# A change to a kernel

A Trainium2 kernel in Tile for eight cores. Each change is traced through the code before it is run; then its result is given, and at the end why.

## The inputs

From the reference program:

~~~python
kernel_name = 'mk_prb_d1_jaxref_r8_a4b6ab'
~~~

The reference program's inputs, by name, type and shape, before any split over the cores:

~~~text
L0_attn_hidden_states: bfloat16 [4, 256, 256]
L0_attn_w_qkv: bfloat16 [256, 8192]
L0_attn_w_z: bfloat16 [256, 4096]
L0_attn_w_b: bfloat16 [256, 32]
L0_attn_w_a: bfloat16 [256, 32]
L0_attn_w_out: bfloat16 [4096, 256]
L0_attn_conv_w: bfloat16 [8192, 4]
L0_attn_dt_bias: bfloat16 [32]
L0_attn_A_log: bfloat16 [32]
L0_attn_norm_weight: bfloat16 [128]
L0_ffn_router_w: bfloat16 [256, 8]
L0_ffn_w1: bfloat16 [8, 256, 1024]
L0_ffn_w2: bfloat16 [8, 512, 256]
L0_ffn_w_gate: bfloat16 [256, 1024]
L0_ffn_w_up: bfloat16 [256, 1024]
L0_ffn_w_down: bfloat16 [1024, 256]
~~~

## The kernel

This version passes the check below. Parts that the changes do not touch are left out, as marked.

~~~python
import numpy as np
import ml_dtypes
import concourse.bass as bass
import concourse.tile as tile
from concourse import mybir
A = mybir.AluOpType
AF = mybir.ActivationFunctionType
BF = mybir.dt.bfloat16
F32 = mybir.dt.float32
CORES = ("core_a", "core_b", "hbm")
def input_shard_spec():
    return {
        "L0_attn_w_z": (None, CORES),
        "L0_attn_w_b": (None, CORES),
        "L0_attn_w_a": (None, CORES),
        "L0_attn_w_out": (CORES, None),
        "L0_attn_dt_bias": (CORES,),
        "L0_attn_A_log": (CORES,),
        "L0_ffn_w1": (CORES, None, None),
        "L0_ffn_w2": (CORES, None, None),
        "L0_ffn_w_gate": (None, CORES),
        "L0_ffn_w_up": (None, CORES),
        "L0_ffn_w_down": (CORES, None),
    }
def bc(ap, axis, n):
    shape = list(ap.shape)
    shape[axis] = n
    return ap.broadcast_to(shape)
def _consts():
# ... lines 30 to 40 left out
    return np.concatenate([ident, sl, u, np.tile(neg, (1, 4)), nstr, ic, bdn], axis=1).astype(ml_dtypes.bfloat16)
def kernel(tc: tile.TileContext, ins: dict, outs: list) -> None:
    nc = tc.nc
    V, S, P, T = nc.vector, nc.scalar, nc.gpsimd, nc.tensor
# ... lines 45 to 48 left out
    cdram = nc.inline_tensor(_consts(), name="cmasks")
    low_np = (np.arange(8)[None, :] < np.arange(8)[:, None]).astype(ml_dtypes.bfloat16)
    lowdram = nc.inline_tensor(np.ascontiguousarray(low_np), name="lowmask")
    with tc.sbuf_pool(name="sb", bufs=1) as sb, tc.sbuf_pool(name="wk", bufs=2) as wk, \
            tc.psum_pool(name="pa", bufs=2) as pap, tc.psum_pool(name="pg", bufs=6) as pgp:
        def pa(dtype=F32):
            return pap.tile([128, 512 if dtype == F32 else 1024], dtype, name="pa", tag="pa")
        def pg(dtype=F32):
            return pgp.tile([128, 512 if dtype == F32 else 1024], dtype, name="pg", tag="pg")
        def evac(e, out, in_):
            (S.copy if e else V.tensor_copy)(out=out, in_=in_)
        early = []
        def expln(**kw):
            early.append(S.activation(**kw).ins)
        def silu(out, in_):
            ins_ = S.activation(out=out, in_=in_, func=AF.Silu).ins
            for e in early:
                tc.add_manual_dep(ins_, e.name, mybir.DependencyInfo(mybir.DependencyClass.NoSync, mybir.DependencyReason.DATA), reason="table order")
        def evacn(e, out, in_):
            if e:
                S.activation(out=out, in_=in_, func=AF.Copy, scale=-1.0)
            else:
                V.tensor_scalar(out=out, in0=in_, scalar1=-1.0, scalar2=None, op0=A.mult)
        kt = lambda ap: ap.rearrange("(k p) c -> p k c", p=128)
        xs = sb.tile([128, 8, 256], BF, name="xs", tag="xs")
# ... lines 74 to 76 left out
        cm = sb.tile([128, 3 * 128 + 512 + 256], BF, name="cm")
        nc.scalar.dma_start(out=cm[:], in_=cdram[:, :])
        ident, SL, U = cm[:, 0:128], cm[:, 128:256], cm[:, 256:384]
        NEG4, NSTR, IC, BDN = cm[:, 384:896], cm[:, 896:1024], cm[:, 1024:1088], cm[:, 1088:1152]
        wsm = sb.tile([128, 2, 17], BF, name="wsm")
        dtA = sb.tile([128, 2, 4], BF, name="dtA")
        P.dma_start(out=dtA[:, 0, :], in_=bc(g("attn_dt_bias")[:].rearrange("(o c) -> o c", o=1), 0, 128))
        P.dma_start(out=dtA[:, 1, :], in_=bc(g("attn_A_log")[:].rearrange("(o c) -> o c", o=1), 0, 128))
# ... lines 85 to 88 left out
        wqk = sb.tile([128, 2, 2, 256], BF, name="wqk")
        wv_ = sb.tile([128, 2, 512], BF, name="wv_")
        cw = sb.tile([128, 8, 4], BF, name="cw")
# ... lines 92 to 97 left out
        lowm = sb.tile([128, 8], BF, name="lowm")
# ... lines 99 to 101 left out
        wz = sb.tile([128, 2, 512], BF, name="wz")
        nc.sync.dma_start(out=wz[:], in_=kt(g("attn_w_z")[:, :]))
        w1 = sb.tile([128, 2, 1024], BF, name="w1")
        nc.sync.dma_start(out=w1[:], in_=g("ffn_w1")[0, :, :].rearrange("(k p) c -> p k c", p=128))
        wga, wup = sb.tile([128, 2, 128], BF, name="wga"), sb.tile([128, 2, 128], BF, name="wup")
        nc.sync.dma_start(out=wga[:], in_=kt(g("ffn_w_gate")[:, :]))
        nc.sync.dma_start(out=wup[:], in_=kt(g("ffn_w_up")[:, :]))
        w2 = sb.tile([128, 4, 256], BF, name="w2")
        nc.sync.dma_start(out=w2[:], in_=g("ffn_w2")[0, :, :].rearrange("(k p) c -> p k c", p=128))
        wdn = sb.tile([128, 256], BF, name="wdn")
        nc.sync.dma_start(out=wdn[:], in_=g("ffn_w_down")[:, :])
        wo = sb.tile([128, 4, 256], BF, name="wo")
        nc.sync.dma_start(out=wo[:], in_=kt(g("attn_w_out")[:, :]))
        nw = sb.tile([128, 1], BF, name="nw")
        nc.sync.dma_start(out=nw[:], in_=g("attn_norm_weight")[:].rearrange("(p o) -> p o", o=1))
        xo = sb.tile([128, 256], BF, name="xo")
        nc.sync.dma_start(out=xo[:], in_=x_in[:, :, :].rearrange("b s d -> (b s) d")[bass.ds(pid * 128, 128), :])
        S.preload_act_table_set("natural_log_exp_and_others")
        ones = sb.tile([128, 128], BF, name="ones")
        V.memset(ones[:], 1.0)
        mhalf = sb.tile([128, 16], F32, name="mhalf")
        V.memset(mhalf[:], -0.5)
        phalf = sb.tile([128, 16], F32, name="phalf")
        V.memset(phalf[:], 0.5)
        mx = sb.tile([128, 8, 4, 260], BF, name="mx")
        V.memset(mx[:, :, :, 0:4], 0.0)
        TTF = [sb.tile([128, 4, 4, 128], BF, name=f"TTF{c}") for c in range(2)]
        st = sb.tile([128, 8, 6], F32, name="st")
        mv = sb.tile([128, 8, 2], F32, name="mv")
        rstd = sb.tile([128, 8], F32, name="rstd")
        nmr = sb.tile([128, 8], F32, name="nmr")
        epsc = sb.tile([128, 1], F32, name="epsc")
        V.memset(epsc[:], 1e-5)
        xn = sb.tile([128, 8, 256], BF, name="xn", tag="xn")
        xrT = sb.tile([128, 2, 1024], BF, name="xrT", tag="xrT")
        xnT = sb.tile([128, 2, 1024], BF, name="xnT")
        for hf in range(2):
            hs = slice(4 * hf, 4 * hf + 4)
            for t in range(4 * hf, 4 * hf + 4):
                V.bn_stats(out=st[:, t, :], in_=xs[:, t, :])
                V.bn_aggr(out=mv[:, t, :], in_=st[:, t, :])
            expln(out=rstd[:, hs], in_=mv[:, hs, 1], func=AF.Ln, bias=epsc[:])
            expln(out=rstd[:, hs], in_=rstd[:, hs], func=AF.Exp, scale=-0.5)
            V.scalar_tensor_tensor(out=nmr[:, hs], in0=mv[:, hs, 0], scalar=-1.0, in1=rstd[:, hs], op0=A.mult, op1=A.mult)
            for t in range(4 * hf, 4 * hf + 4):
                V.tensor_scalar(out=xn[:, t, :], in0=xs[:, t, :], scalar1=rstd[:, t:t + 1], scalar2=nmr[:, t:t + 1], op0=A.mult, op1=A.add)
            for k in range(2):
                pt = pg(BF)
                for t in range(4):
                    T.transpose(pt[:, t * 128:(t + 1) * 128], xn[:, hf * 4 + t, k * 128:(k + 1) * 128], ident)
                evac(k, xnT[:, k, hf * 512:(hf + 1) * 512], pt[:, 0:512])
        for hf in range(2):
            for k in range(2):
                pt = pg(BF)
                for t in range(4):
                    T.transpose(pt[:, t * 128:(t + 1) * 128], xs[:, hf * 4 + t, k * 128:(k + 1) * 128], ident)
# ... lines 158 to 163 left out
        for k in range(2):
            T.matmul(cs_ps[:, 0:17], lhsT=ones[:], rhs=wsm[:, k, :], start=(k == 0), stop=(k == 1))
        cs = sb.tile([128, 17], F32, name="cs")
        V.tensor_copy(out=cs[:], in_=cs_ps[:, 0:17])
        pj = sb.tile([128, 8, 17], F32, name="pj")
        pj2 = sb.tile([128, 8, 17], F32, name="pj2")
        b8 = lambda ap, n: bc(ap.unsqueeze(2), 2, n)
        V.tensor_tensor(out=pj[:], in0=ps[:, 0:136].rearrange("p (t c) -> p t c", c=17), in1=b8(rstd[:], 17), op=A.mult)
        V.tensor_tensor(out=pj2[:], in0=b8(nmr[:], 17), in1=bc(cs[:].unsqueeze(1), 1, 8), op=A.mult)
        V.tensor_tensor(out=pj[:], in0=pj[:], in1=pj2[:], op=A.add)
        def proj(ct, mk=pg, flip=0):
            w = lambda k: wqk[:, k, ct // 2, (ct % 2) * 128:(ct % 2) * 128 + 128] if ct < 4 else wv_[:, k, (ct - 4) * 128:(ct - 3) * 128]
            for hf in range(2):
                pp = mk()
                for k in range(2):
                    T.matmul(pp[:], lhsT=w(k), rhs=xnT[:, k, hf * 512:(hf + 1) * 512], start=(k == 0), stop=(k == 1))
                evac((hf + flip) % 2, mx[:, ct, 2 * hf:2 * hf + 2, 4:260], pp[:].rearrange("p (b t) -> p b t", b=2))
        dg = sb.tile([128, 8, 4, 64], BF, name="dg")
        for c in range(8):
            P.tensor_tensor(out=dg[:, c, :, :], in0=bc(IC.unsqueeze(1), 1, 4), in1=bc(cw[:, c, :].unsqueeze(2), 2, 64), op=A.mult)
        for ct in (0, 2, 1, 3):
            proj(ct)
        ab = sb.tile([128, 2, 8, 4], F32, name="ab")
        aa = sb.tile([128, 8, 4], F32, name="aa")
        gg = sb.tile([128, 8, 4], F32, name="gg")
        g16 = sb.tile([128, 8, 4], BF, name="g16")
        beta = sb.tile([128, 8, 4], F32, name="beta")
        lnb = sb.tile([128, 8, 4], F32, name="lnb")
        eA = sb.tile([128, 4], F32, name="eA")
        h8 = lambda ap: bc(ap.unsqueeze(1), 1, 8)
        expln(out=eA[:], in_=dtA[:, 1, :], func=AF.Exp)
        V.tensor_tensor(out=aa[:], in0=pj[:, :, 9:13], in1=h8(dtA[:, 0, :]), op=A.add)
        V.scalar_tensor_tensor(out=ab[:, 0], in0=aa[:], scalar=-1.0, in1=aa[:], op0=A.mult, op1=A.max)
        V.tensor_scalar(out=ab[:, 1], in0=pj[:, :, 13:17], scalar1=-80.0, scalar2=None, op0=A.max)
        expln(out=ab[:], in_=ab[:], func=AF.Exp, scale=-1.0)
        V.tensor_scalar(out=beta[:], in0=ab[:, 1], scalar1=1.0, scalar2=None, op0=A.add)
        expln(out=ab[:], in_=ab[:], func=AF.Ln, bias=1.0)
        V.scalar_tensor_tensor(out=gg[:], in0=aa[:], scalar=0.0, in1=ab[:, 0], op0=A.max, op1=A.add)
        V.scalar_tensor_tensor(out=gg[:], in0=gg[:], scalar=-1.0, in1=h8(eA[:]), op0=A.mult, op1=A.mult)
        V.tensor_scalar(out=lnb[:], in0=ab[:, 1], scalar1=-1.0, scalar2=None, op0=A.mult)
        V.tensor_copy(out=g16[:], in_=gg[:])
        V.reciprocal(out=beta[:], in_=beta[:])
        E = sb.tile([128, 8, 4, 128], BF, name="E")
        NA = sb.tile([128, 8, 4, 128], BF, name="NA")
        EB = sb.tile([128, 8, 4, 64], BF, name="EB")
        E21 = sb.tile([128, 4, 2, 4, 128], BF, name="E21")
        LO, HI = slice(0, 64), slice(64, 128)
        hv2 = (LO, HI)
        def decay(b):
            gU = wk.tile([128, 2, 4, 128], BF, name="gU", tag="gU")
            for c in range(2):
                t = 2 * b + c
                for h in range(4):
                    V.tensor_scalar(out=gU[:, c, h, :], in0=U, scalar1=gg[:, t, h:h + 1], scalar2=None, op0=A.mult)
                sg = pg()
                T.matmul(sg[:], lhsT=ident, rhs=NEG4, start=True, stop=False)
                T.matmul(sg[:], lhsT=SL, rhs=gU[:, c].rearrange("p h i -> p (h i)"), start=False, stop=True)
                if t % 4 != 3:
                    for h in range(4):
                        expln(out=E[:, t, h, :], in_=sg[:, h * 128:(h + 1) * 128], func=AF.Exp, bias=lnb[:, t, h:h + 1])
                else:
                    e0 = wk.tile([128, 4, 128], BF, name="e0", tag="e0")
                    expln(out=e0[:], in_=sg[:].rearrange("p (h i) -> p h i", h=4), func=AF.Exp)
                    for h in range(4):
                        V.tensor_scalar(out=E[:, t, h, :], in0=e0[:, h, :], scalar1=beta[:, t, h:h + 1], scalar2=None, op0=A.mult)
                for hv in hv2:
                    P.tensor_tensor(out=EB[hv, t, :, :], in0=E[hv, t, :, hv], in1=bc(BDN[hv, :].unsqueeze(1), 1, 4), op=A.mult)
            sg = pg()
            T.matmul(sg[:].rearrange("p (h i) -> p h i", h=4), lhsT=SL, rhs=bc(g16[:, 2 * b, :].unsqueeze(2), 2, 128), start=True, stop=False)
            T.matmul(sg[:], lhsT=ones[:], rhs=gU[:, 1].rearrange("p h i -> p (h i)"), start=False, stop=True)
            e0 = wk.tile([128, 4, 128], BF, name="e0", tag="e0")
            expln(out=e0[:], in_=sg[:].rearrange("p (h i) -> p h i", h=4), func=AF.Exp)
            for h in range(4):
                V.tensor_scalar(out=E21[:, b, 0, h, :], in0=e0[:, h, :], scalar1=beta[:, 2 * b, h:h + 1], scalar2=None, op0=A.mult)
        for b in range(4):
            decay(b)
        rw = sb.tile([128, 8], F32, name="rw")
        m8 = sb.tile([128, 8, 8], F32, name="m8")
        for t in range(8):
            V.max(out=m8[:, t, :], in_=pj[:, t, 0:8])
        d2 = sb.tile([128, 8, 2], F32, name="d2")
        V.tensor_tensor(out=d2[:, :, 0], in0=m8[:, :, 1], in1=m8[:, :, 0], op=A.subtract)
        V.tensor_tensor(out=d2[:, :, 1], in0=pj[:, :, 8], in1=m8[:, :, 0], op=A.subtract)
        expln(out=d2[:], in_=d2[:], func=AF.Exp)
        KQ = sb.tile([128, 2, 2, 2, 512], BF, name="KQ")
        sq = sb.tile([128, 2, 2, 2, 512], BF, name="sq", tag="sq")
        for kh in range(2):
            for kq in range(2):
                ct = (1 - kq) * 2 + kh
                pc = [pg(), pg()]
                for j in range(4):
                    for a in range(2):
# ... lines 256 to 270 left out
        ssq = sb.tile([128, 4, 2, 2, 2], F32, name="ssq")
        for th in range(2):
            V.tensor_scalar(out=ssq[:, 2 * th:2 * th + 2].rearrange("p b c k q -> p (b c k q)"), in0=pss[th][:, 0:16], scalar1=1e-6, scalar2=None, op0=A.add)
        rk2 = sb.tile([128, 4, 2, 2], F32, name="rk2")
        V.reciprocal(out=rk2[:], in_=ssq[:, :, :, :, 0])
        rki = sb.tile([128, 4, 2, 2], F32, name="rki")
        P.tensor_tensor(out=rki[:], in0=ssq[:, :, :, :, 0], in1=phalf[:].rearrange("p (b c k) -> p b c k", b=4, c=2), op=A.pow)
        rqc = sb.tile([128, 4, 2, 2], F32, name="rqc")
        G1 = sb.tile([128, 4, 2, 2, 256], BF, name="G1")
        G2 = sb.tile([128, 4, 2, 2, 128], BF, name="G2")
        XTA = [sb.tile([128, 4, 2, 2, 64], BF, name=f"XTA{c}") for c in range(2)]
        def gscale(e, out, in_, sc):
            if e:
                S.activation(out=out, in_=in_, func=AF.Copy, scale=sc)
            else:
                V.tensor_scalar(out=out, in0=in_, scalar1=sc, scalar2=None, op0=A.mult)
        def gram(bl, c):
            n = 256 if c == 0 else 128
            G = G1 if c == 0 else G2
            o = bl * 256 + c * 128
            for kh in range(2):
                pp = [pg(), pg()]
                pv = [p_[:, 0:2 * n].rearrange("p (q t) -> p q t", q=2) for p_ in pp]
                for a in range(2):
                    for th in range(2):
                        T.matmul(pv[th], lhsT=KQ[hv2[th], kh, 0, a, o:o + 128], rhs=KQ[hv2[th], kh, :, a, o:o + n], start=(a == 0), stop=(a == 1), tile_position=(64 * th, 0))
                for th in range(2):
                    b = 2 * th + bl
                    gscale((kh + th) % 2, G[:, b, kh], pv[th], rk2[:, b, c, kh:kh + 1])
            for b in (bl, bl + 2):
                t = 2 * b + c
                for hv in hv2:
                    V.tensor_tensor(out=XTA[c][hv, b], in0=bc(G[hv, b, :, 0:1, hv], 2, 2), in1=EB[hv, t].rearrange("p (s m) j -> p s m j", s=2), op=A.mult)
        km = lambda ap: ap.rearrange("p (k m) i -> p k m i", k=2)
        def np_(t):
            b, c = t // 2, t % 2
            for q, dst in ((0, NA), (1, E)):
                src = G1[:, b, :, q, 0:128] if c == 0 else G2[:, b, :, q, :]
                V.tensor_tensor(out=km(dst[:, t]), in0=bc(src.unsqueeze(2), 2, 2), in1=km(E[:, t]), op=A.mult)
        def np21(b):
            for q in (1, 0):
                V.tensor_tensor(out=km(E21[:, b, q]), in0=bc(G1[:, b, :, q:q + 1, 128:256], 2, 2), in1=km(E21[:, b, 0]), op=A.mult)
        for bl in range(2):
            gram(bl, 0)
        vv = sb.tile([128, 8, 4, 128], BF, name="vv")
        vs = vv
        zs = sb.tile([128, 8, 512], BF, name="zs")
        act = sb.tile([128, 5, 1024], BF, name="act")
        mo = sb.tile([128, 8, 256], BF, name="mo")
        def vconv(b):
            pc = [pa(), pa()]
            for c in range(2):
                for h in range(4):
                    o = (c * 4 + h) * 64
                    for j in range(4):
                        for a in range(2):
                            T.matmul(pc[a][:, o:o + 64], lhsT=mx[hv2[a], 4 + h, b, c * 128 + 1 + j:c * 128 + 129 + j], rhs=dg[hv2[a], 4 + h, j, :], start=(j == 0), stop=(j == 3), tile_position=(64 * a, 0))
            for a in range(2):
                silu(out=vv[:, 2 * b:2 * b + 2, :, 64 * a:64 * a + 64], in_=pc[a][:].rearrange("p (c h x) -> p c h x", c=2, h=4))
            for t in (2 * b, 2 * b + 1):
                for kh in range(2):
                    V.tensor_scalar(out=vs[:, t, 2 * kh:2 * kh + 2, :], in0=vv[:, t, 2 * kh:2 * kh + 2, :], scalar1=rki[:, t // 2, t % 2, kh:kh + 1], scalar2=None, op0=A.mult)
        def zproj(t):
            pz = pa()
            for k in range(2):
                T.matmul(pz[:], lhsT=xnT[:, k, t * 128:(t + 1) * 128], rhs=wz[:, k, :], start=(k == 0), stop=(k == 1))
            silu(out=zs[:, t, :], in_=pz[:])
        def glu(i, hf):
            tk = slice(hf * 512, hf * 512 + 512)
            pgt = pa()
            for k in range(2):
                lw = w1[:, k, i * 128:(i + 1) * 128] if i < 4 else wga[:, k, :]
                T.matmul(pgt[:], lhsT=lw, rhs=xnT[:, k, tk], start=(k == 0), stop=(k == 1))
            sgl = wk.tile([128, 512], BF, name="sgl", tag="sgl")
            silu(out=sgl[:], in_=pgt[:])
            pu = pa()
            for k in range(2):
                lw = w1[:, k, 512 + i * 128:512 + (i + 1) * 128] if i < 4 else wup[:, k, :]
                T.matmul(pu[:], lhsT=lw, rhs=xnT[:, k, tk], start=(k == 0), stop=(k == 1))
            V.tensor_tensor(out=act[:, i, tk], in0=pu[:], in1=sgl[:], op=A.mult)
        def route():
            rt1 = sb.tile([128, 8, 8], F32, name="rt1")
            rt2 = sb.tile([128, 8, 8], F32, name="rt2")
            own = bc(pj[:, :, 8:9], 2, 8)
            V.tensor_tensor(out=rt1[:], in0=pj[:, :, 0:8], in1=own, op=A.is_equal)
            V.tensor_tensor(out=rt1[:], in0=rt1[:], in1=h8(lowm[:]), op=A.mult)
            V.tensor_tensor(out=rt2[:], in0=pj[:, :, 0:8], in1=own, op=A.is_gt)
            V.tensor_tensor(out=rt1[:], in0=rt1[:], in1=rt2[:], op=A.add)
            rank = sb.tile([128, 8], F32, name="rank")
            V.tensor_reduce(out=rank[:], in_=rt1[:], axis=mybir.AxisListType.X, op=A.add)
            den = sb.tile([128, 8], F32, name="den")
            V.tensor_scalar(out=den[:], in0=d2[:, :, 0], scalar1=1.0, scalar2=None, op0=A.add)
            V.reciprocal(out=den[:], in_=den[:])
            V.scalar_tensor_tensor(out=rw[:], in0=rank[:], scalar=1.5, in1=d2[:, :, 1], op0=A.is_lt, op1=A.mult)
            V.tensor_tensor(out=rw[:], in0=rw[:], in1=den[:], op=A.mult)
        def moe_out(t):
            pe_ = pa()
            tk = slice(t * 128, (t + 1) * 128)
            for i in range(4):
                T.matmul(pe_[:, 0:256], lhsT=act[:, i, tk], rhs=w2[:, i, :], start=(i == 0), stop=(i == 3))
            gscale(t % 2, mo[:, t, :], pe_[:, 0:256], rw[:, t:t + 1])
        wos = sb.tile([128, 4, 256], BF, name="wos")
        nwf = sb.tile([128, 1], F32, name="nwf")
        def prep():
            V.tensor_scalar(out=rqc[:], in0=ssq[:, :, :, :, 1], scalar1=1.28e-4, scalar2=None, op0=A.mult)
            V.tensor_copy(out=nwf[:], in_=nw[:])
            P.tensor_scalar(out=wos[:], in0=wo[:], scalar1=nwf[:, 0:1], scalar2=None, op0=A.mult)
            for c in range(2):
                P.memset(TTF[c][HI, :, :, 0:64], 0.0)
        def lv0(c, p, st_):
            B0 = st_["B0"]
            for r in range(2):
                ps_ = pg()
                pv = ps_[:].rearrange("p (b m x) -> p b m x", b=2, m=2)
                for bi in range(2):
                    b = p + 2 * bi
                    for i in range(2):
                        tp = (64 * r, 64 * i)
                        T.matmul(pv[hv2[i], bi, :, 0:64], lhsT=IC[hv2[r], :], rhs=XTA[c][hv2[r], b, i, :, :], start=True, stop=True, tile_position=tp)
                        for m in range(2):
                            T.matmul(pv[hv2[i], bi, m, 64:128], lhsT=XTA[c][hv2[r], b, i, m, :], rhs=IC[hv2[r], :], start=True, stop=True, tile_position=tp)
                evac(r, B0[:, p::2, r], pv)
        def lv1(c, b, st_):
            B0, A1 = st_["B0"], st_["A1"]
            for r in range(2):
                ps_ = pg()
                pv = ps_[:, 0:384].rearrange("p (m x) -> p m x", m=2)
                for i in range(2):
                    tp = (64 * r, 64 * i)
                    T.matmul(pv[hv2[i], :, 64:128], lhsT=IC[hv2[r], :], rhs=B0[hv2[r], b, i, :, 0:64], start=True, stop=True, tile_position=tp, skip_group_check=True)
                    T.matmul(pv[hv2[i], :, 64:128], lhsT=IC[hv2[r], :], rhs=bc(IC[hv2[r], :].unsqueeze(1), 1, 2), start=False, stop=True, tile_position=tp, skip_group_check=True)
                    for m in range(2):
                        Xb, XTb = B0[hv2[r], b, i, m, 64:128], B0[hv2[r], b, i, m, 0:64]
                        T.matmul(pv[hv2[i], m, 0:64], lhsT=Xb, rhs=XTb, start=True, stop=True, tile_position=tp, skip_group_check=True)
                        T.matmul(pv[hv2[i], m, 128:192], lhsT=XTb, rhs=Xb, start=True, stop=True, tile_position=tp, skip_group_check=True)
                evac(r, A1[:, b, r], pv)
        def lvg(c, b, src, dst):
            for r in range(2):
                ps_ = pg()
                pv = ps_[:, 0:384].rearrange("p (m x) -> p m x", m=2)
                for i in range(2):
                    tp = (64 * r, 64 * i)
                    for m in range(2):
                        s_ = src[hv2[r], b, i, m, :]
                        T.matmul(pv[hv2[i], m, 0:128], lhsT=s_[:, 128:192], rhs=s_[:, 0:128], start=True, stop=True, tile_position=tp, skip_group_check=True)
                        T.matmul(pv[hv2[i], m, 128:192], lhsT=s_[:, 0:64], rhs=s_[:, 128:192], start=True, stop=True, tile_position=tp, skip_group_check=True)
                    T.matmul(pv[hv2[i], :, 64:128], lhsT=IC[hv2[r], :], rhs=src[hv2[r], b, i, :, 64:128], start=False, stop=True, tile_position=tp, skip_group_check=True)
                evac((r + b) % 2, dst[:, b, r], pv)
        def lv4(c, p, st_):
            A3, B4 = st_["A3"], st_["B4"]
            for r in range(2):
                ps_ = pg()
                pv = ps_[:].rearrange("p (b m x) -> p b m x", b=2, m=2)
                for bi in range(2):
                    b = p + 2 * bi
                    for i in range(2):
                        tp = (64 * r, 64 * i)
                        for m in range(2):
                            s_ = A3[hv2[r], b, i, m, :]
                            T.matmul(pv[hv2[i], bi, m, 0:64], lhsT=s_[:, 128:192], rhs=s_[:, 64:128], start=True, stop=True, tile_position=tp, skip_group_check=True)
                            T.matmul(pv[hv2[i], bi, m, 64:128], lhsT=s_[:, 0:64], rhs=s_[:, 128:192], start=True, stop=True, tile_position=tp, skip_group_check=True)
                        T.matmul(pv[hv2[i], bi, :, 0:64], lhsT=IC[hv2[r], :], rhs=A3[hv2[r], b, i, :, 64:128], start=False, stop=True, tile_position=tp, skip_group_check=True)
                        T.matmul(pv[hv2[i], bi, :, 64:128], lhsT=IC[hv2[r], :], rhs=bc(IC[hv2[r], :].unsqueeze(1), 1, 2), start=False, stop=True, tile_position=tp, skip_group_check=True)
                evac(r, B4[:, p::2, r], pv)
        def lv5(c, p, st_):
            B4, TS = st_["B4"], st_["TS"]
            for r in range(2):
                ps_ = pg()
                pv = ps_[:].rearrange("p (b m x) -> p b m x", b=2, m=2)
                for bi in range(2):
                    b = p + 2 * bi
                    for i in range(2):
                        tp = (64 * r, 64 * i)
                        for m in range(2):
                            tt, xi = B4[hv2[r], b, i, m, 0:64], B4[hv2[r], b, i, m, 64:128]
                            T.matmul(pv[hv2[i], bi, m, 0:64], lhsT=xi, rhs=tt, start=True, stop=True, tile_position=tp)
                            T.matmul(pv[hv2[i], bi, m, 64:128], lhsT=tt, rhs=xi, start=True, stop=True, tile_position=tp)
                bs, hs = slice(p, 4, 2), slice(2 * r, 2 * r + 2)
                evac(r, TS[:, bs, hs, :], pv[:, :, :, 64:128])
                evac(r, TTF[c][LO, bs, hs, 0:64], pv[LO, :, :, 0:64])
                evac(r, TTF[c][HI, bs, hs, 64:128], pv[HI, :, :, 0:64])
        def mrg1(c, p, st_):
            TS, W = st_["TS"], st_["W"]
            bs = slice(p, 4, 2)
            for a in range(2):
                r0, r1 = slice(64 * a, 64 * a + 32), slice(64 * a + 32, 64 * a + 64)
                ps_ = pg()
                pv = ps_[:, 0:256].rearrange("p (b h x) -> p b h x", b=2, h=4)
                for bi in range(2):
                    for h in range(4):
                        b = p + 2 * bi
                        T.matmul(pv[r1, bi, h, :], lhsT=NA[r0, 2 * b + c, h, r1], rhs=TS[r0, b, h, 0:32], start=True, stop=True, tile_position=(64 * a, 64 * a + 32))
                evacn(a, W[r1, bs], pv[r1])
        def mrg2(c, p, st_):
            TS, W = st_["TS"], st_["W"]
# ... lines 466 to 482 left out
        def mrg3(c, p, st_):
            TS, W6 = st_["TS"], st_["W6"]
            ps_ = pg()
            pv = ps_[:].rearrange("p (b h x) -> p b h x", b=2, h=4)
            for bi in range(2):
                for h in range(4):
                    b = p + 2 * bi
                    T.matmul(pv[HI, bi, h, :], lhsT=NA[LO, 2 * b + c, h, HI], rhs=TS[LO, b, h, :], start=True, stop=True, tile_position=(0, 64))
            evacn(p, W6[HI, p::2], pv[HI])
        def mrg4(c, p, st_):
            W6 = st_["W6"]
            ps_ = pg()
            pv = ps_[:].rearrange("p (b h x) -> p b h x", b=2, h=4)
            for bi in range(2):
                for h in range(4):
                    b = p + 2 * bi
                    T.matmul(pv[LO, bi, h, :], lhsT=W6[HI, b, h, :], rhs=TTF[c][HI, b, h, HI], start=True, stop=True, tile_position=(64, 0))
            evac(1 - p, TTF[c][LO, p::2, :, HI], pv[LO])
        def wave_tiles(c):
            mk = lambda n, sh: sb.tile([128, 4] + sh, BF, name=f"{n}_{c}", tag="sq" if n == "A1" else n)
            return {"B0": mk("B0", [2, 2, 128]), "A1": mk("A1", [2, 2, 192]), "B2": mk("B2", [2, 2, 192]), "A3": mk("A3", [2, 2, 192]),
                    "B4": mk("B4", [2, 2, 128]), "TS": mk("TS", [4, 64]), "W": mk("W", [4, 32]), "W6": mk("W6", [4, 64])}
        def levels(c, st_):
            for p in range(2):
                lv0(c, p, st_)
            for b in (0, 2, 1, 3):
                lv1(c, b, st_)
            for b in (0, 2, 1, 3):
                lvg(c, b, st_["A1"], st_["B2"])
            for b in (0, 2, 1, 3):
                lvg(c, b, st_["B2"], st_["A3"])
            for f in (lv4, lv5):
                for p in range(2):
                    f(c, p, st_)
        def merges(c, st_):
            for f in (mrg1, mrg2, mrg3, mrg4):
                for p in range(2):
                    f(c, p, st_)
        part = sb.tile([128, 8, 256], BF, name="part", tag="xrT")
        Y = sb.tile([128, 8, 4, 128], BF, name="Y")
        R1 = sb.tile([128, 4, 4, 128], BF, name="R1")
        po_, rr_, og_ = {}, {}, {}
        def ysolve(t, mk):
            b, c = t // 2, t % 2
            py = mk()
            rhs = vs[:, t] if c == 0 else R1[:, b]
            for h in range(4):
                T.matmul(py[:, h * 128:(h + 1) * 128], lhsT=TTF[c][:, b, h, :], rhs=rhs[:, h, :], start=True, stop=True)
            evac(b % 2, Y[:, t].rearrange("p h c -> p (h c)"), py[:])
        def cross(b, mk):
            px = mk()
            for h in range(4):
                T.matmul(px[:, h * 128:(h + 1) * 128], lhsT=E21[:, b, 0, h, :], rhs=Y[:, 2 * b, h, :], start=True, stop=True)
            V.tensor_tensor(out=R1[:, b].rearrange("p h c -> p (h c)"), in0=vs[:, 2 * b + 1].rearrange("p h c -> p (h c)"), in1=px[:], op=A.subtract)
        def ocalc(t, mk):
            b, c = t // 2, t % 2
            po = mk()
            po_[t] = po
            for h in range(4):
                hs = slice(h * 128, (h + 1) * 128)
                T.matmul(po[:, hs], lhsT=E[:, t, h, :], rhs=Y[:, t, h, :], start=True, stop=(c == 0))
                if c == 1:
                    T.matmul(po[:, hs], lhsT=E21[:, b, 1, h, :], rhs=Y[:, 2 * b, h, :], start=False, stop=True)
            ss = wk.tile([128, 4], F32, name="ss", tag="ss", bufs=4)
            junk = wk.tile([128, 128], BF, name="junk", tag="junk")
            for h in range(4):
                S.activation(out=junk[:], in_=po[:, h * 128:(h + 1) * 128], func=AF.Square, accum_out=ss[:, h:h + 1])
            rr = wk.tile([128, 2, 2], F32, name="rr", tag="rr", bufs=4)
            V.scalar_tensor_tensor(out=rr[:], in0=ss[:].rearrange("p (k h) -> p k h", k=2), scalar=1.0 / 128, in1=bc(rqc[:, b, c, :].unsqueeze(2), 2, 2), op0=A.mult, op1=A.add)
            r = wk.tile([128, 4], F32, name="r", tag="r", bufs=4)
            P.tensor_tensor(out=r[:], in0=rr[:].rearrange("p k h -> p (k h)"), in1=mhalf[:, 0:4], op=A.pow)
            rr_[t] = r
        def ogate(t):
            og = zs[:, t, :]
            for h in range(4):
                hs = slice(h * 128, (h + 1) * 128)
                V.scalar_tensor_tensor(out=og[:, hs], in0=po_[t][:, hs], scalar=rr_[t][:, h:h + 1], in1=zs[:, t, hs], op0=A.mult, op1=A.mult)
            og_[t] = og
        def oproj(t, mk):
            pt = mk(BF)
            for h in range(4):
                T.transpose(pt[:, h * 128:(h + 1) * 128], og_[t][:, h * 128:(h + 1) * 128], ident)
            oT = wk.tile([128, 512], BF, name="oT", tag="oT", bufs=2)
            S.copy(out=oT[:], in_=pt[:, 0:512])
            tk = slice(t * 128, (t + 1) * 128)
            pf = mk()
            T.matmul(pf[:, 0:256], lhsT=act[:, 4, tk], rhs=wdn[:], start=True, stop=False)
            for h in range(4):
                T.matmul(pf[:, 0:256], lhsT=oT[:, h * 128:(h + 1) * 128], rhs=wos[:, h, :], start=False, stop=(h == 3))
            V.tensor_tensor(out=part[:, t, :], in0=pf[:, 0:256], in1=mo[:, t, :], op=A.add)
        st0 = wave_tiles(0)
        levels(0, st0)
        for t in (0, 4, 2, 6):
            np_(t)
        prep()
        merges(0, st0)
        for bl in range(2):
            gram(bl, 1)
        for h in range(4):
            proj(4 + h, pa, h)
        for b in (0, 2, 1, 3):
            vconv(b)
        for b in (0, 2, 1, 3):
            ysolve(2 * b, pa)
        st1 = wave_tiles(1)
        levels(1, st1)
        for b in (0, 2, 1, 3):
            np21(b)
            cross(b, pa)
        for t in (1, 5, 3, 7):
            np_(t)
        merges(1, st1)
        for t in (0, 4, 2, 6):
            zproj(t)
        for b in (0, 2, 1, 3):
            ocalc(2 * b, pa)
            ogate(2 * b)
        for b in (0, 2, 1, 3):
            ysolve(2 * b + 1, pg)
        for t in (1, 5, 3, 7):
            zproj(t)
        for b in (0, 2, 1, 3):
            ocalc(2 * b + 1, pg)
            ogate(2 * b + 1)
        route()
        for i in (4, 0, 1, 2, 3):
            for hf in range(2):
                glu(i, hf)
        for t in (0, 4, 2, 6, 1, 5, 3, 7):
            moe_out(t)
            oproj(t, pa)
        from concourse.kernels.custom_comms import mesh
        parts = sb.tile([128, 8, 256], BF, name="parts", tag="xn")
        mesh.tile_mesh_alltoall_device(tc, parts[:], part[:], "R p S c -> S p R c", replica_groups=groups)
        s1 = sb.tile([128, 4, 256], F32, name="s1", tag="sq")
        V.tensor_tensor(out=s1[:], in0=parts[:, 0:4], in1=parts[:, 4:8], op=A.add)
        V.tensor_tensor(out=s1[:, 0:2], in0=s1[:, 0:2], in1=s1[:, 2:4], op=A.add)
        V.tensor_tensor(out=s1[:, 0], in0=s1[:, 0], in1=s1[:, 1], op=A.add)
        fin = sb.tile([128, 256], BF, name="fin")
        V.tensor_tensor(out=fin[:], in0=s1[:, 0], in1=xo[:], op=A.add)
        every = sb.tile([128, 8, 256], BF, name="every", tag="xs")
        mesh.tile_mesh_allgather_device(tc, every[:], fin[:], "R p c -> S p R c", replica_groups=groups)
        nc.sync.dma_start(out=out[:, :, :].rearrange("b (h p) d -> p (b h) d", p=128), in_=every[:])
~~~

## The check

Each version is built for the chip and then run in the instruction-level simulator with its race detector on. The run must end, and the outputs must be finite and agree with the reference within bounds. A version can fail by a data race, a semaphore race, a deadlock, NaN or inf, wrong values, a read of memory that it has not written, or a refusal by the build. The simulator fills memory that was never written with NaN and refuses most reads of bytes that still belong to an earlier tile. Tile gives a tile its slot at its first write; tiles of one tag take their slots in the order in which the code first writes them, while other ready work may be reordered; a deadlock over slots is found when the kernel is built. The race detector takes semaphore waits and drains, with what follows from them, as order. Queue order serves between TensorE's matmuls and transposes, except in the row-tile case below; on another engine it does not order a compute instruction's write after an earlier compute instruction's read, whatever the distance. It also counts as data races, when nothing orders them, two engines on one PSUM bank and 32-partition quadrant, reads included; two matmuls from different row tiles of one tiling mode into one bank and quadrant; and two Pool instructions in which different Q7 cores both read or both write the same 16 partitions, the cores being counted from each operand's start partition. A wait on an engine's compute instruction covers its earlier compute instructions. Most reads of SBUF or PSUM bytes last written under another tensor's name are refused, padding included.

## Change 1, to the kernel above

~~~diff
--- before.py
+++ after.py
@@ -50,11 +50,18 @@
     low_np = (np.arange(8)[None, :] < np.arange(8)[:, None]).astype(ml_dtypes.bfloat16)
     lowdram = nc.inline_tensor(np.ascontiguousarray(low_np), name="lowmask")
     with tc.sbuf_pool(name="sb", bufs=1) as sb, tc.sbuf_pool(name="wk", bufs=2) as wk, \
-            tc.psum_pool(name="pa", bufs=2) as pap, tc.psum_pool(name="pg", bufs=6) as pgp:
+            tc.psum_pool(name="pa", bufs=2) as pap, tc.psum_pool(name="pg", bufs=4) as pgp, \
+            tc.psum_pool(name="pf", bufs=2) as pfp:
         def pa(dtype=F32):
             return pap.tile([128, 512 if dtype == F32 else 1024], dtype, name="pa", tag="pa")
         def pg(dtype=F32):
             return pgp.tile([128, 512 if dtype == F32 else 1024], dtype, name="pg", tag="pg")
+        def pf(dtype=F32):
+            return pfp.tile([128, 512 if dtype == F32 else 1024], dtype, name="pf", tag="pf")
+        turn = [0]
+        def evx():
+            turn[0] += 1
+            return "AADAD"[turn[0] % 5] == "A"
         def evac(e, out, in_):
             (S.copy if e else V.tensor_copy)(out=out, in_=in_)
         early = []
@@ -126,6 +133,9 @@
         mx = sb.tile([128, 8, 4, 260], BF, name="mx")
         V.memset(mx[:, :, :, 0:4], 0.0)
         TTF = [sb.tile([128, 4, 4, 128], BF, name=f"TTF{c}") for c in range(2)]
+        warm = pa()
+        for _ in range(12):
+            T.matmul(warm[:].rearrange("p (h i) -> p h i", h=4), lhsT=ones[:], rhs=bc(ones[:].unsqueeze(1), 1, 4), start=True, stop=True)
         st = sb.tile([128, 8, 6], F32, name="st")
         mv = sb.tile([128, 8, 2], F32, name="mv")
         rstd = sb.tile([128, 8], F32, name="rstd")
@@ -144,7 +154,10 @@
             expln(out=rstd[:, hs], in_=rstd[:, hs], func=AF.Exp, scale=-0.5)
             V.scalar_tensor_tensor(out=nmr[:, hs], in0=mv[:, hs, 0], scalar=-1.0, in1=rstd[:, hs], op0=A.mult, op1=A.mult)
             for t in range(4 * hf, 4 * hf + 4):
-                V.tensor_scalar(out=xn[:, t, :], in0=xs[:, t, :], scalar1=rstd[:, t:t + 1], scalar2=nmr[:, t:t + 1], op0=A.mult, op1=A.add)
+                if hf == 0:
+                    S.activation(out=xn[:, t, :], in_=xs[:, t, :], func=AF.Identity, scale=rstd[:, t:t + 1], bias=nmr[:, t:t + 1])
+                else:
+                    V.tensor_scalar(out=xn[:, t, :], in0=xs[:, t, :], scalar1=rstd[:, t:t + 1], scalar2=nmr[:, t:t + 1], op0=A.mult, op1=A.add)
             for k in range(2):
                 pt = pg(BF)
                 for t in range(4):
@@ -171,7 +184,7 @@
         V.tensor_tensor(out=pj[:], in0=ps[:, 0:136].rearrange("p (t c) -> p t c", c=17), in1=b8(rstd[:], 17), op=A.mult)
         V.tensor_tensor(out=pj2[:], in0=b8(nmr[:], 17), in1=bc(cs[:].unsqueeze(1), 1, 8), op=A.mult)
         V.tensor_tensor(out=pj[:], in0=pj[:], in1=pj2[:], op=A.add)
-        def proj(ct, mk=pg, flip=0):
+        def proj(ct, mk=pf, flip=0):
             w = lambda k: wqk[:, k, ct // 2, (ct % 2) * 128:(ct % 2) * 128 + 128] if ct < 4 else wv_[:, k, (ct - 4) * 128:(ct - 3) * 128]
             for hf in range(2):
                 pp = mk()
@@ -205,7 +218,6 @@
         V.reciprocal(out=beta[:], in_=beta[:])
         E = sb.tile([128, 8, 4, 128], BF, name="E")
         NA = sb.tile([128, 8, 4, 128], BF, name="NA")
-        EB = sb.tile([128, 8, 4, 64], BF, name="EB")
         E21 = sb.tile([128, 4, 2, 4, 128], BF, name="E21")
         LO, HI = slice(0, 64), slice(64, 128)
         hv2 = (LO, HI)
@@ -213,12 +225,15 @@
             gU = wk.tile([128, 2, 4, 128], BF, name="gU", tag="gU")
             for c in range(2):
                 t = 2 * b + c
-                for h in range(4):
-                    V.tensor_scalar(out=gU[:, c, h, :], in0=U, scalar1=gg[:, t, h:h + 1], scalar2=None, op0=A.mult)
-                sg = pg()
+                if b % 2:
+                    P.tensor_tensor(out=gU[:, c], in0=bc(U.unsqueeze(1), 1, 4), in1=bc(g16[:, t, :].unsqueeze(2), 2, 128), op=A.mult)
+                else:
+                    for h in range(4):
+                        V.tensor_scalar(out=gU[:, c, h, :], in0=U, scalar1=gg[:, t, h:h + 1], scalar2=None, op0=A.mult)
+                sg = pa()
                 T.matmul(sg[:], lhsT=ident, rhs=NEG4, start=True, stop=False)
                 T.matmul(sg[:], lhsT=SL, rhs=gU[:, c].rearrange("p h i -> p (h i)"), start=False, stop=True)
-                if t % 4 != 3:
+                if b % 2 == 0:
                     for h in range(4):
                         expln(out=E[:, t, h, :], in_=sg[:, h * 128:(h + 1) * 128], func=AF.Exp, bias=lnb[:, t, h:h + 1])
                 else:
@@ -226,15 +241,10 @@
                     expln(out=e0[:], in_=sg[:].rearrange("p (h i) -> p h i", h=4), func=AF.Exp)
                     for h in range(4):
                         V.tensor_scalar(out=E[:, t, h, :], in0=e0[:, h, :], scalar1=beta[:, t, h:h + 1], scalar2=None, op0=A.mult)
-                for hv in hv2:
-                    P.tensor_tensor(out=EB[hv, t, :, :], in0=E[hv, t, :, hv], in1=bc(BDN[hv, :].unsqueeze(1), 1, 4), op=A.mult)
-            sg = pg()
+            sg = pa()
             T.matmul(sg[:].rearrange("p (h i) -> p h i", h=4), lhsT=SL, rhs=bc(g16[:, 2 * b, :].unsqueeze(2), 2, 128), start=True, stop=False)
             T.matmul(sg[:], lhsT=ones[:], rhs=gU[:, 1].rearrange("p h i -> p (h i)"), start=False, stop=True)
-            e0 = wk.tile([128, 4, 128], BF, name="e0", tag="e0")
-            expln(out=e0[:], in_=sg[:].rearrange("p (h i) -> p h i", h=4), func=AF.Exp)
-            for h in range(4):
-                V.tensor_scalar(out=E21[:, b, 0, h, :], in0=e0[:, h, :], scalar1=beta[:, 2 * b, h:h + 1], scalar2=None, op0=A.mult)
+            expln(out=E21[:, b, 0], in_=sg[:].rearrange("p (h i) -> p h i", h=4), func=AF.Exp)
         for b in range(4):
             decay(b)
         rw = sb.tile([128, 8], F32, name="rw")
@@ -245,7 +255,7 @@
         V.tensor_tensor(out=d2[:, :, 0], in0=m8[:, :, 1], in1=m8[:, :, 0], op=A.subtract)
         V.tensor_tensor(out=d2[:, :, 1], in0=pj[:, :, 8], in1=m8[:, :, 0], op=A.subtract)
         expln(out=d2[:], in_=d2[:], func=AF.Exp)
-        KQ = sb.tile([128, 2, 2, 2, 512], BF, name="KQ")
+        KQ = sb.tile([128, 2, 2, 2, 512], BF, name="KQ", tag="KQ")
         sq = sb.tile([128, 2, 2, 2, 512], BF, name="sq", tag="sq")
         for kh in range(2):
             for kq in range(2):
@@ -299,8 +309,10 @@
                     gscale((kh + th) % 2, G[:, b, kh], pv[th], rk2[:, b, c, kh:kh + 1])
             for b in (bl, bl + 2):
                 t = 2 * b + c
+                GB = wk.tile([128, 2, 1, 64], BF, name="GB", tag="GB", bufs=4)
                 for hv in hv2:
-                    V.tensor_tensor(out=XTA[c][hv, b], in0=bc(G[hv, b, :, 0:1, hv], 2, 2), in1=EB[hv, t].rearrange("p (s m) j -> p s m j", s=2), op=A.mult)
+                    V.tensor_tensor(out=GB[hv], in0=G[hv, b, :, 0:1, hv], in1=bc(BDN[hv, :].unsqueeze(1), 1, 2).unsqueeze(2), op=A.mult)
+                    V.tensor_tensor(out=XTA[c][hv, b], in0=bc(GB[hv], 2, 2), in1=E[hv, t, :, hv].rearrange("p (s m) j -> p s m j", s=2), op=A.mult)
         km = lambda ap: ap.rearrange("p (k m) i -> p k m i", k=2)
         def np_(t):
             b, c = t // 2, t % 2
@@ -308,6 +320,8 @@
                 src = G1[:, b, :, q, 0:128] if c == 0 else G2[:, b, :, q, :]
                 V.tensor_tensor(out=km(dst[:, t]), in0=bc(src.unsqueeze(2), 2, 2), in1=km(E[:, t]), op=A.mult)
         def np21(b):
+            for h in range(4):
+                V.tensor_scalar(out=E21[:, b, 0, h, :], in0=E21[:, b, 0, h, :], scalar1=beta[:, 2 * b, h:h + 1], scalar2=None, op0=A.mult)
             for q in (1, 0):
                 V.tensor_tensor(out=km(E21[:, b, q]), in0=bc(G1[:, b, :, q:q + 1, 128:256], 2, 2), in1=km(E21[:, b, 0]), op=A.mult)
         for bl in range(2):
@@ -318,7 +332,7 @@
         act = sb.tile([128, 5, 1024], BF, name="act")
         mo = sb.tile([128, 8, 256], BF, name="mo")
         def vconv(b):
-            pc = [pa(), pa()]
+            pc = [pf(), pf()]
             for c in range(2):
                 for h in range(4):
                     o = (c * 4 + h) * 64
@@ -331,19 +345,19 @@
                 for kh in range(2):
                     V.tensor_scalar(out=vs[:, t, 2 * kh:2 * kh + 2, :], in0=vv[:, t, 2 * kh:2 * kh + 2, :], scalar1=rki[:, t // 2, t % 2, kh:kh + 1], scalar2=None, op0=A.mult)
         def zproj(t):
-            pz = pa()
+            pz = pf()
             for k in range(2):
                 T.matmul(pz[:], lhsT=xnT[:, k, t * 128:(t + 1) * 128], rhs=wz[:, k, :], start=(k == 0), stop=(k == 1))
             silu(out=zs[:, t, :], in_=pz[:])
         def glu(i, hf):
             tk = slice(hf * 512, hf * 512 + 512)
-            pgt = pa()
+            pgt = pf()
             for k in range(2):
                 lw = w1[:, k, i * 128:(i + 1) * 128] if i < 4 else wga[:, k, :]
                 T.matmul(pgt[:], lhsT=lw, rhs=xnT[:, k, tk], start=(k == 0), stop=(k == 1))
             sgl = wk.tile([128, 512], BF, name="sgl", tag="sgl")
             silu(out=sgl[:], in_=pgt[:])
-            pu = pa()
+            pu = pf()
             for k in range(2):
                 lw = w1[:, k, 512 + i * 128:512 + (i + 1) * 128] if i < 4 else wup[:, k, :]
                 T.matmul(pu[:], lhsT=lw, rhs=xnT[:, k, tk], start=(k == 0), stop=(k == 1))
@@ -364,7 +378,7 @@
             V.scalar_tensor_tensor(out=rw[:], in0=rank[:], scalar=1.5, in1=d2[:, :, 1], op0=A.is_lt, op1=A.mult)
             V.tensor_tensor(out=rw[:], in0=rw[:], in1=den[:], op=A.mult)
         def moe_out(t):
-            pe_ = pa()
+            pe_ = pf()
             tk = slice(t * 128, (t + 1) * 128)
             for i in range(4):
                 T.matmul(pe_[:, 0:256], lhsT=act[:, i, tk], rhs=w2[:, i, :], start=(i == 0), stop=(i == 3))
@@ -374,7 +388,7 @@
         def prep():
             V.tensor_scalar(out=rqc[:], in0=ssq[:, :, :, :, 1], scalar1=1.28e-4, scalar2=None, op0=A.mult)
             V.tensor_copy(out=nwf[:], in_=nw[:])
-            P.tensor_scalar(out=wos[:], in0=wo[:], scalar1=nwf[:, 0:1], scalar2=None, op0=A.mult)
+            V.tensor_scalar(out=wos[:], in0=wo[:], scalar1=nwf[:, 0:1], scalar2=None, op0=A.mult)
             for c in range(2):
                 P.memset(TTF[c][HI, :, :, 0:64], 0.0)
         def lv0(c, p, st_):
@@ -389,7 +403,7 @@
                         T.matmul(pv[hv2[i], bi, :, 0:64], lhsT=IC[hv2[r], :], rhs=XTA[c][hv2[r], b, i, :, :], start=True, stop=True, tile_position=tp)
                         for m in range(2):
                             T.matmul(pv[hv2[i], bi, m, 64:128], lhsT=XTA[c][hv2[r], b, i, m, :], rhs=IC[hv2[r], :], start=True, stop=True, tile_position=tp)
-                evac(r, B0[:, p::2, r], pv)
+                evac(evx(), B0[:, p::2, r], pv)
         def lv1(c, b, st_):
             B0, A1 = st_["B0"], st_["A1"]
             for r in range(2):
@@ -403,7 +417,7 @@
                         Xb, XTb = B0[hv2[r], b, i, m, 64:128], B0[hv2[r], b, i, m, 0:64]
                         T.matmul(pv[hv2[i], m, 0:64], lhsT=Xb, rhs=XTb, start=True, stop=True, tile_position=tp, skip_group_check=True)
                         T.matmul(pv[hv2[i], m, 128:192], lhsT=XTb, rhs=Xb, start=True, stop=True, tile_position=tp, skip_group_check=True)
-                evac(r, A1[:, b, r], pv)
+                evac(evx(), A1[:, b, r], pv)
         def lvg(c, b, src, dst):
             for r in range(2):
                 ps_ = pg()
@@ -415,7 +429,7 @@
                         T.matmul(pv[hv2[i], m, 0:128], lhsT=s_[:, 128:192], rhs=s_[:, 0:128], start=True, stop=True, tile_position=tp, skip_group_check=True)
                         T.matmul(pv[hv2[i], m, 128:192], lhsT=s_[:, 0:64], rhs=s_[:, 128:192], start=True, stop=True, tile_position=tp, skip_group_check=True)
                     T.matmul(pv[hv2[i], :, 64:128], lhsT=IC[hv2[r], :], rhs=src[hv2[r], b, i, :, 64:128], start=False, stop=True, tile_position=tp, skip_group_check=True)
-                evac((r + b) % 2, dst[:, b, r], pv)
+                evac(evx(), dst[:, b, r], pv)
         def lv4(c, p, st_):
             A3, B4 = st_["A3"], st_["B4"]
             for r in range(2):
@@ -431,7 +445,7 @@
                             T.matmul(pv[hv2[i], bi, m, 64:128], lhsT=s_[:, 0:64], rhs=s_[:, 128:192], start=True, stop=True, tile_position=tp, skip_group_check=True)
                         T.matmul(pv[hv2[i], bi, :, 0:64], lhsT=IC[hv2[r], :], rhs=A3[hv2[r], b, i, :, 64:128], start=False, stop=True, tile_position=tp, skip_group_check=True)
                         T.matmul(pv[hv2[i], bi, :, 64:128], lhsT=IC[hv2[r], :], rhs=bc(IC[hv2[r], :].unsqueeze(1), 1, 2), start=False, stop=True, tile_position=tp, skip_group_check=True)
-                evac(r, B4[:, p::2, r], pv)
+                evac(evx(), B4[:, p::2, r], pv)
         def lv5(c, p, st_):
             B4, TS = st_["B4"], st_["TS"]
             for r in range(2):
@@ -446,9 +460,10 @@
                             T.matmul(pv[hv2[i], bi, m, 0:64], lhsT=xi, rhs=tt, start=True, stop=True, tile_position=tp)
                             T.matmul(pv[hv2[i], bi, m, 64:128], lhsT=tt, rhs=xi, start=True, stop=True, tile_position=tp)
                 bs, hs = slice(p, 4, 2), slice(2 * r, 2 * r + 2)
-                evac(r, TS[:, bs, hs, :], pv[:, :, :, 64:128])
-                evac(r, TTF[c][LO, bs, hs, 0:64], pv[LO, :, :, 0:64])
-                evac(r, TTF[c][HI, bs, hs, 64:128], pv[HI, :, :, 0:64])
+                e_ = evx()
+                evac(e_, TS[:, bs, hs, :], pv[:, :, :, 64:128])
+                evac(e_, TTF[c][LO, bs, hs, 0:64], pv[LO, :, :, 0:64])
+                evac(e_, TTF[c][HI, bs, hs, 64:128], pv[HI, :, :, 0:64])
         def mrg1(c, p, st_):
             TS, W = st_["TS"], st_["W"]
             bs = slice(p, 4, 2)
@@ -519,7 +534,7 @@
                 for p in range(2):
                     f(c, p, st_)
         part = sb.tile([128, 8, 256], BF, name="part", tag="xrT")
-        Y = sb.tile([128, 8, 4, 128], BF, name="Y")
+        Y = sb.tile([128, 8, 4, 128], BF, name="Y", tag="KQ")
         R1 = sb.tile([128, 4, 4, 128], BF, name="R1")
         po_, rr_, og_ = {}, {}, {}
         def ysolve(t, mk):
@@ -574,31 +589,30 @@
         levels(0, st0)
         for t in (0, 4, 2, 6):
             np_(t)
-        prep()
         merges(0, st0)
         for bl in range(2):
             gram(bl, 1)
+        st1 = wave_tiles(1)
+        levels(1, st1)
         for h in range(4):
-            proj(4 + h, pa, h)
+            proj(4 + h, pf, h)
         for b in (0, 2, 1, 3):
             vconv(b)
         for b in (0, 2, 1, 3):
             ysolve(2 * b, pa)
-        st1 = wave_tiles(1)
-        levels(1, st1)
-        for b in (0, 2, 1, 3):
             np21(b)
             cross(b, pa)
         for t in (1, 5, 3, 7):
             np_(t)
         merges(1, st1)
+        prep()
+        for b in (0, 2, 1, 3):
+            ysolve(2 * b + 1, pa)
         for t in (0, 4, 2, 6):
             zproj(t)
         for b in (0, 2, 1, 3):
             ocalc(2 * b, pa)
             ogate(2 * b)
-        for b in (0, 2, 1, 3):
-            ysolve(2 * b + 1, pg)
         for t in (1, 5, 3, 7):
             zproj(t)
         for b in (0, 2, 1, 3):
@@ -610,9 +624,10 @@
                 glu(i, hf)
         for t in (0, 4, 2, 6, 1, 5, 3, 7):
             moe_out(t)
+        for t in (0, 4, 2, 6, 1, 5, 3, 7):
             oproj(t, pa)
         from concourse.kernels.custom_comms import mesh
-        parts = sb.tile([128, 8, 256], BF, name="parts", tag="xn")
+        parts = sb.tile([128, 8, 256], BF, name="parts")
         mesh.tile_mesh_alltoall_device(tc, parts[:], part[:], "R p S c -> S p R c", replica_groups=groups)
         s1 = sb.tile([128, 4, 256], F32, name="s1", tag="sq")
         V.tensor_tensor(out=s1[:], in0=parts[:, 0:4], in1=parts[:, 4:8], op=A.add)
@@ -620,6 +635,6 @@
         V.tensor_tensor(out=s1[:, 0], in0=s1[:, 0], in1=s1[:, 1], op=A.add)
         fin = sb.tile([128, 256], BF, name="fin")
         V.tensor_tensor(out=fin[:], in0=s1[:, 0], in1=xo[:], op=A.add)
-        every = sb.tile([128, 8, 256], BF, name="every", tag="xs")
+        every = sb.tile([128, 8, 256], BF, name="every")
         mesh.tile_mesh_allgather_device(tc, every[:], fin[:], "R p c -> S p R c", replica_groups=groups)
         nc.sync.dma_start(out=out[:, :, :].rearrange("b (h p) d -> p (b h) d", p=128), in_=every[:])
~~~

### Trace

1. Hunks in order.
- PSUM pools: `pg` goes from 6 to 4 buffers; new pool `pf` has 2; `evx()` is a Python counter.
- `warm = pa()` with 12 matmuls.
- `xn` for `hf == 0` moves to ScalarE Identity.
- `proj` defaults to `pf`.
- `EB` is deleted; `gU` for odd `b` moves to Pool; `sg` uses `pa`; `E` takes its bias path on even `b`; `E21[:, b, 0]` is written without beta.
- `KQ` gets tag "KQ".
- `GB` is added in `gram`; beta is applied in `np21`.
- `vconv`, `zproj`, `glu`, `moe_out` use `pf`.
- `wos` moves to VectorE.
- Evacuations use `evx()`.
- `Y` gets tag "KQ".
- `prep()`, `levels(1)`, `ysolve` of odd tiles and `oproj` move.
- `parts` and `every` lose their shared tags.

2. PSUM count: 2 + 4 + 2 = 8 tiles of 2 KiB, and the Trainium skill's PSUM page gives 8 banks per partition. It fits. `vconv` takes two `pf` at once, exactly its two slots. `gram` holds two of four `pg`. `glu` holds `pgt` until its silu, then `pu`. In `oproj` the local `pf = mk()` shadows the function only inside `oproj`; `moe_out` sees the outer one. No cycle appears.

3. `warm`: are its operands written? `V.memset(ones[:], 1.0)` stands earlier. The rhs is [128,4,128], 512 columns, one bank, each matmul with start. The slot frees after the last matmul. Closed.

4. ScalarE Identity: `scale=rstd[:, t:t + 1]` and `bias=nmr[:, t:t + 1]` are [128,1] pointers written just before. It computes xs*rstd+nmr, the same as the VectorE form. The function is cheap filler present with the exp/ln set. Closed.

5. `decay`: for b=0, t=0,1 use VectorE `gU` and the `lnb` bias path; for b=1, t=2,3 use Pool `gU` from `U` and `g16`, then `e0` times `beta`. `g16` is written by `V.tensor_copy(out=g16[:], in_=gg[:])` before `decay`. All these Pool operands begin at partition 0 and lie in SBUF. For b=3 the path is that of b=1. exp(x+lnb) and exp(x)*beta agree, since `lnb` is -ln(1+e^-b). Closed.

6. Is `E21` missing beta anywhere it is read? Its readers are `cross` (q=0) and `ocalc` (q=1). `np21(b)` multiplies slot 0 by beta, writes q=1 from it, then q=0 in place, and `np21(b)` precedes `cross(b, pa)`. Closed.

7. `GB`: shape [128,2,1,64], halves LO and HI each written before the matching read. Both inputs start on the same partition. `E[hv, t, :, hv]` must still hold the decay: `gram(bl, 0)` precedes `np_(0,4,2,6)`, and `gram(bl, 1)` reads odd t before `np_(1,5,3,7)`. With `EB` gone no remaining printed line names it. Closed.

8. "KQ" slot: `KQ` is 2*2*2*512*2 = 8192 bytes, and `Y` is 8*4*128*2 = 8192. The last `KQ` reader is `gram(1, 1)`; the first `Y` write is in `ysolve(0, pa)`, later in code. No earlier `KQ` reader needs `Y`. Closed.

9. Space: `EB` frees 4096 and `Y` 8192; `parts` and `every` cost 4096 each and `GB` 4*256 = 1024. Net is 3072 bytes less. Closed.

10. Wave tiles: `TS`, `W`, `W6` of wave 0 are read by `merges(0, st0)`, which still precedes `levels(1, st1)`. The "sq" order stays `sq`, `A1_0`, `A1_1`, `s1`. Closed.

11. `lv5`: one `e_ = evx()` covers its three reads, so one engine reads that bank. Whatever engine is drawn in other levels, each tile has one evacuation. Closed.

12. `prep()` does four things: `rqc`, `nwf`, `wos` and `P.memset(TTF[c][HI, :, :, 0:64], 0.0)` for both c. `rqc` is first read in `ocalc`, and `wos` in `oproj`; both come after the new position. What of `TTF[0]`?

13. The new calling order is `levels(0)`, `np_`, `merges(0)`, `gram(.,1)`, `levels(1)`, `proj`, `vconv`, then for b=0 `ysolve(0, pa)`, `np21`, `cross`, through b=2, 1, 3, then `np_`, `merges(1)`, and only then `prep()`. `ysolve(0)` has c=0 and issues `lhsT=TTF[c][:, b, h, :]`, that is `TTF[0][:, 0, h, 0:128]` on all 128 partitions, including 64–127, columns 0–63.

14. Who has written partitions 64–127, columns 0–63 of `TTF[0]` by then? `lv5` writes `TTF[c][LO, bs, hs, 0:64]` and `TTF[c][HI, bs, hs, 64:128]`. `mrg4` writes `TTF[c][LO, p::2, :, HI]`. `mrg1` and `mrg3` write `W` and `W6`. `mrg2` is left out, so its writes are not counted; the printed lines leave that block to the memset alone. `TTF` is allocated with nothing written between it and `warm`.

15. Could Tile move the memset ahead of `ysolve`? Tile tracks dependencies in trace order: the memset comes after the read, so it is a write after a read and waits for it. The four `ysolve(2b)` calls, first b=0 and last b=3, all read the block unwritten. `TTF0` has its own tag with one tile, so the bytes are not another tile's; they were never written and hold the NaN fill. The matmul contracts over all 128 partitions, so outputs 0–63 of `Y[:, 0]` would also take it in. For c=1, `ysolve(2b+1)` follows `prep()`, so that half is sound.

16. Remaining places: `oproj` in its own loop reads `mo`, `act`, `wos`, all written earlier; `oT` has two buffers. `parts` and `every` are new names whose writers are the mesh calls. No fault.

17. Weighing: the only fault found is certain on every schedule, the first TensorE read of `TTF[0][HI, :, :, 0:64]` before its zeroing. The forecast is a read of memory that was never written, met at `ysolve(0, pa)`; the NaN class is the near alternative.

Verdict before the run: it reads memory that it has not written, or goes out of bounds (chance of passing: 4 in 100).

### Result

The version read memory that it had not written, or went out of bounds.

~~~text
concourse.bass_interp.WorkerFailure: Worker process crashed during simulation: 1 (exit code 1), 2 (exit code 1), 3 (exit code 1), 4 (exit code 1), 5 (exit code 1), 6 (exit code 1), 7 (exit code 1), 8 (exit code 1)
Worker 1 raised RuntimeError: Attempt to read data for sbuf tensor TTF0_162 (id: 27) accessed memory that's partially uninitialized
(The other workers' errors are in this exception's `raised`, and on stderr.)
~~~

## Trying a fix

Steps 12 to 15 found it: the refused `TTF0_162` is `TTF[0]`, whose partitions 64 to 127, columns 0 to 63, `ysolve(0, pa)` reads before `prep()`. A repair must zero them earlier; at the allocation the zeroing precedes every reader in both waves, and `prep()` stays late.

~~~diff
--- before.py
+++ after.py
@@ -131,7 +131,10 @@
         phalf = sb.tile([128, 16], F32, name="phalf")
         V.memset(phalf[:], 0.5)
+        LO, HI = slice(0, 64), slice(64, 128)
         mx = sb.tile([128, 8, 4, 260], BF, name="mx")
         V.memset(mx[:, :, :, 0:4], 0.0)
         TTF = [sb.tile([128, 4, 4, 128], BF, name=f"TTF{c}") for c in range(2)]
+        for c in range(2):
+            V.memset(TTF[c][HI, :, :, 0:64], 0.0)
         warm = pa()
         for _ in range(12):
@@ -220,5 +223,4 @@
         NA = sb.tile([128, 8, 4, 128], BF, name="NA")
         E21 = sb.tile([128, 4, 2, 4, 128], BF, name="E21")
-        LO, HI = slice(0, 64), slice(64, 128)
         hv2 = (LO, HI)
         def decay(b):
@@ -390,6 +392,4 @@
             V.tensor_copy(out=nwf[:], in_=nw[:])
             V.tensor_scalar(out=wos[:], in0=wo[:], scalar1=nwf[:, 0:1], scalar2=None, op0=A.mult)
-            for c in range(2):
-                P.memset(TTF[c][HI, :, :, 0:64], 0.0)
         def lv0(c, p, st_):
             B0 = st_["B0"]
~~~

The memsets now precede `ysolve(0, pa)` in trace order, so its matmuls wait for them; `lv5` and `mrg4` write other blocks of `TTF`. `LO` and `HI` must be defined before the new lines, hence their move. VectorE carries the memsets, so no Pool write starts at partition 64 and no Q7 core overlap arises. No bytes are added. A race or wrong values in the late phases, hidden by the early stop, remain the risk. Chance of passing: 85 in 100.

The patched version passed the check.

The run confirms that zeroing both blocks at the allocation is enough, in the simulator; the patched version was not run on a chip. The patch cures the fault. It takes the memsets out of the late `prep()` and off Pool, and the run does not show that moving them to VectorE was needed. Nothing else in the change is undone. "no Pool write starts at partition 64" holds for the printed lines. No other printed place needs mending.

## Why change 1 failed

The deciding rule, that unwritten memory may as a rule not be read, comes from the check. Tile follows the order of the code for accesses to the same bytes, so a memset written after the read cannot serve it. Before the change, `prep()` stood before `merges(0, st0)`, and so before every solve.

A chip would be harmed (not run). The matmul contracts over all 128 partitions, so whatever bytes lay in the block would enter output partitions 0–63 of the solve, and nothing printed makes them zero before that read.

The trace in hindsight. The forecast was right. Steps 13 to 15 decided it, and they hold. Recounted: 2 + 4 + 2 = 8 banks; 8192 bytes for both `KQ` and `Y`; 4096 + 8192 freed against 4096 + 4096 + 1024 leaves 3072 less. Step 16 calls `parts` and `every` new names, but they keep their names and only lose their shared tags. Step 14 left `mrg2` uncounted because it is partly left out; the message, with the pass of the patched version, which moves only these memsets and the definition of `LO` and `HI` and puts the memsets on VectorE, bears out that it does not fill the block in time.

To carry over. When a change moves a helper that bundles several small preparations, list every buffer it writes, a constant zero block included, and find the first read of each in the new calling order.
